# A change to a kernel

A Trainium2 kernel in Tile. Each change is traced through the code before it is run; then its result is given, and at the end why.

## The inputs

The reference program's inputs, by name, type and shape:

~~~text
x: float32 [64, 128, 512]
fside_16xSxS_0: float32 [16, 128, 128]
cond_64: float32 [64, 64]
mask_BxS_bk0: bool [64, 128]
mask_BxS_bf1: bool [64, 128]
L0_cond_g_in: float32 [512]
L0_cond_null_attn_bias: float32 [16]
L0_cond_Wq: float32 [512, 1024]
L0_cond_Wkv: float32 [512, 128]
L0_cond_Wo: float32 [1024, 512]
L0_cond_g_out: float32 [512]
L1_cond_g_norm: float32 [512]
L1_cond_Wq: float32 [512, 1024]
L1_cond_Wkv: float32 [512, 128]
L1_cond_q_scale: float32 [64]
L1_cond_k_scale: float32 [64]
L1_cond_null_attn_bias: float32 [16]
L1_cond_w0: float32 [1, 512]
L1_cond_b0: float32 [512]
L1_cond_g0: float32 [512]
L1_cond_w1: float32 [512, 512]
L1_cond_b1: float32 [512]
L1_cond_g1: float32 [512]
L1_cond_w2: float32 [512, 16]
L1_cond_b2: float32 [16]
L1_cond_Wout: float32 [1024, 512]
L1_cond_g_out: float32 [512]
~~~

## The kernel

This version passes the check below. Parts that the changes do not touch are left out, as marked.

~~~python
from contextlib import ExitStack
import concourse.bass as bass
import concourse.tile as tile
from concourse import mybir
from concourse.masks import make_identity
from concourse._compat import with_exitstack
F32 = mybir.dt.float32
F32R = mybir.dt.float32r
I32 = mybir.dt.int32
U8 = mybir.dt.uint8
AF = mybir.ActivationFunctionType
ALU = mybir.AluOpType
AX = mybir.AxisListType
PSUM = bass.MemoryType.PSUM
P = 128
S = 128
DIM = 512
H = 16
DH = 64
NC = DIM // P
NP = H // 2
NQ = H * DH
WC = 18 * DH
BANKS = (
# ... lines 25 to 27 left out
KEYC = (16 * DH, 0)
VALC = (17 * DH, DH)
QHEADS = (((14, 16),), ((0, 4), (4, 8), (8, 12), (12, 16)))
QCOLS = (((0, 16, 0),), ((0, 16, 2 * DH),))
HQ = S // 2
KC = 3 * HQ
KN = KC + 2
NT = 4
SQ = 32
NS = S // SQ
SCALED = (1, 3)
MB = 2
EPS = 1e-5
NEG = -1e38
BIG = 3e38
NORM2_MIN = 1e-24
ENGINES = {
# ... lines 45 to 50 left out
def tile_two_attention_layers(ctx: ExitStack, tc: tile.TileContext, a, out: bass.AP):
    nc = tc.nc
    x = a["x"]
    B = x.shape[0]
    def pool(name, bufs, **kw):
        return ctx.enter_context(tc.tile_pool(name=name, bufs=bufs, **kw))
    const = pool("const", 1)
    def cons(shape, name, dt=F32):
        return const.tile(shape, dt, tag=name, name=name)
    wts = pool("wts", 1)
    stg = pool("stg", 1)
    p1 = pool("p1", 1)
    p2 = pool("p2", 2)
    p4 = pool("p4", 4)
    ps = pool("s", 5)
    ps_sim = pool("ps_sim", 2, space=PSUM)
    ps_tr = pool("ps_tr", 3, space=PSUM)
# ... lines 68 to 70 left out
    mid = pdr.tile([B, S, DIM], F32, tag="mid", name="mid")
    bias1 = pdr.tile([P, 4, 2, KN], F32, tag="bias1", name="bias1")
    ident = cons([P, P], "ident")
    neghalf = cons([P, 7], "neghalf")
    NB = 2
# ... lines 76 to 82 left out
    nvrow = cons([P, DH], "nvrow")
# ... lines 84 to 91 left out
    def pow_neghalf(t, n):
        nc.gpsimd.tensor_tensor(t, t, neghalf[:, 0:n], ALU.pow)
    def ln_stats(src, root=True):
        st = p4.tile([P, 6], F32, tag="st", name="st")
        nc.vector.bn_stats(st, src)
        mv = p4.tile([P, 2], F32, tag="mv", name="mv")
        nc.vector.bn_aggr(mv, st)
        rs = p4.tile([P, 1], F32, tag="rs", name="rs")
        if root:
            ln_root((mv, rs))
        return mv, rs
    def ln_root(stats):
        mv, rs = stats[0:2]
        nc.gpsimd.tensor_scalar_add(rs, mv[:, 1:2], EPS)
        pow_neghalf(rs, 1)
    def split_lo(lo, src, hi):
        nc.vector.tensor_tensor(lo, src, hi.bitcast(F32), ALU.subtract)
    def in_both(t, row):
        for m in range(2):
            nc.sync.dma_start(out=t[m * DH : (m + 1) * DH, :], in_=row[:, None])
    def null_bias(L):
        t = p1.tile([P, 4, 2], F32, tag=f"nbias{L}", name="nbias")
        rows = a[names[L][5]].rearrange("(g m t) -> m g t", m=2, t=2)
        for m in range(2):
            with nc.allow_non_contiguous_dma(reason="8 biases, once"):
                nc.sync.dma_start(
                    out=t[m * HQ : (m + 1) * HQ], in_=rows[m].partition_broadcast(HQ)
                )
        return t
    def null_halves(L, col):
        hi, lo = nulls[L]
        nc.vector.tensor_copy(hi, col)
        split_lo(lo, col, hi)
    def prep_layer(L, w, raws):
        g_in, Wq, Wkv = (a[n] for n in names[L][0:3])
        def first():
            w["gin"] = p1.tile([P, NC], F32, tag=f"gin{L}", name="gin")
            with nc.allow_non_contiguous_dma(reason="512 gains, once"):
                nc.sync.dma_start(out=w["gin"], in_=g_in.rearrange("(c p) -> p c", p=P))
            w["wh"] = wts.tile([P, NC, WC], F32R, tag=f"wh{L}", name="wh")
            w["wl"] = wts.tile([P, NC, WC], F32R, tag=f"wl{L}", name="wl")
        def load(c):
            cs = slice(c * P, (c + 1) * P)
            raw = w["raw", c] = raws(c)
            for h0, nh, n0 in QCOLS[L]:
                nc.sync.dma_start(
                    out=raw[:, n0 : n0 + nh * DH], in_=Wq[cs, h0 * DH : (h0 + nh) * DH]
                )
            nk_ = 1 if VALC[L] == KEYC[L] + DH else 2
            for n0, k0 in ((KEYC[L], 0), (VALC[L], DH))[0:nk_]:
                width = 2 * DH // nk_
                nc.sync.dma_start(out=raw[:, n0 : n0 + width], in_=Wkv[cs, k0 : k0 + width])
        def high(c, n0=0, n1=WC):
            nc.scalar.activation(
                w["wh"][:, c, n0:n1], w["raw", c][:, n0:n1], AF.Copy,
                scale=w["gin"][:, c : c + 1],
            )
        def low(c, n0=0, n1=WC):
            nc.vector.scalar_tensor_tensor(
                w["wl"][:, c, n0:n1], w["raw", c][:, n0:n1], w["gin"][:, c : c + 1],
                w["wh"][:, c, n0:n1].bitcast(F32), ALU.mult, ALU.subtract,
            )
        return first, load, high, low
    def prep_out(L, w, raws, held):
        Wo = a[names[L][3]].rearrange("(c p) m -> p c m", p=P)
        tags = ("woh", "wol") if L == 0 else ("wh0", "wl0")
        def first():
            for k, part in enumerate(("woh", "wol")):
                w[part] = wts.tile([P, NP, DIM], F32R, tag=tags[k], name=part)
        def load(m):
            w["rawo", m] = raws(m)
            nc.sync.dma_start(out=w["rawo", m], in_=Wo[:, held * m : held * m + held, :])
        def part(hp):
            return w["rawo", hp // held][:, hp % held, :]
        def high(hp):
            if "woh" not in w:
                first()
            nc.scalar.copy(w["woh"][:, hp, :], part(hp))
        def low(hp):
            split_lo(w["wol"][:, hp, :], part(hp), w["woh"][:, hp, :])
        def gain():
            w["gout"] = p1.tile([P, DIM], F32, tag="gout", name="gout")
            nc.sync.dma_start(out=w["gout"], in_=a[names[L][4]].partition_broadcast(P))
# ... lines 175 to 177 left out
    def by_column(t):
        return t.rearrange("p (c k b) -> p c b k", b=2, k=SQ)
    def columns(t):
        return t.rearrange("p (c b k) -> p c b k", b=2, k=SQ)
    def causal():
        both = p1.tile([P, KC + S], F32, tag="yn", name="causal")
# ... lines 184 to 189 left out
        for m in range(2):
            half = slice(m * HQ, (m + 1) * HQ)
            nc.sync.dma_start(out=both[half, 0:HQ], in_=rows[0:HQ, 0:HQ])
            nc.sync.dma_start(out=both[half, HQ:KC], in_=rows[HQ:S, :])
        return both[:, 0:KC]
    def load_bias0(g):
        raw = p1.tile([P, 2, KC], F32, tag=f"o{'hl'[g % 2]}{g // 2}", name="rawb")
        for m in range(2):
            heads = a["fside_16xSxS_0"][4 * g + 2 * m : 4 * g + 2 * m + 2]
            half = slice(m * HQ, (m + 1) * HQ)
            for q, c0, c1 in ((0, 0, HQ), (HQ, HQ, KC)):
                nc.sync.dma_start(
                    out=raw[half, :, c0:c1],
                    in_=heads[:, q : q + HQ, 0 : c1 - c0].rearrange("t q k -> q t k"),
                )
        return raw
    def place_null(out, nb):
        nc.scalar.copy(out[:, :, 0 :: KN - 1], nb[:, :, None].to_broadcast([P, 2, 2]))
    def bias0(raw, hidden, nb, out):
        nc.gpsimd.tensor_tensor(
            raw, raw, hidden[:, None, :].to_broadcast([P, 2, KC]), ALU.add
        )
        for t in range(2):
            nc.scalar.copy(columns(out[:, t, 1 : KC + 1]), by_column(raw[:, t, :]))
        place_null(out, nb)
    def prep_bias1():
        d = {}
        def rows():
            big = wts.tile([P, 7, DIM], F32, tag="wh1", name="rows")
            for n, name in enumerate(("w0", "b0", "g0", "b1", "g1")):
                src = a[f"L1_cond_{name}"]
                if len(src.shape) == 2:
# ... lines 222 to 224 left out
            d["w1"] = wts.tile([P, NC, DIM], F32, tag="wl1", name="w1")
# ... lines 226 to 244 left out
        def null_norm():
            nn = d["nn"] = cons([P, 1], "nn")
            nc.vector.scalar_tensor_tensor(ks2, ks2, 8.0, d["ksc"], ALU.mult, ALU.mult)
            sq = p2.tile([P, DH], F32, tag="sq", name="sq")
            nc.vector.tensor_tensor(sq, nk, nk, ALU.mult)
            nc.vector.tensor_reduce(nn, sq, AX.X, ALU.add)
        def null_root():
            nc.gpsimd.tensor_scalar_max(d["nn"], d["nn"], NORM2_MIN)
            pow_neghalf(d["nn"], 1)
        def null_key():
            col = d["nn"]
            nc.vector.scalar_tensor_tensor(
                col, col, d["q_scale"], d["k_scale"], ALU.mult, ALU.mult
            )
            nc.vector.scalar_tensor_tensor(col, col, 8.0, nkcol, ALU.mult, ALU.mult)
            null_halves(1, col)
        def position():
            posi = d["posi"] = p4.tile([P, 1], I32, tag="posi", name="posi")
            nc.gpsimd.iota(posi, [[0, 1]], base=0, channel_multiplier=1)
        def first():
            d["h"] = p1.tile([P, 2, DIM], F32, tag="work", name="h0")
            h = d["h"][:, 0, :]
            pos = p4.tile([P, 1], F32, tag="pos", name="pos")
            nc.vector.tensor_copy(pos, d["posi"])
            nc.vector.scalar_tensor_tensor(h, d["w0"], pos, d["b0"], ALU.mult, ALU.add)
            d["stats"] = ln_stats(h, root=False)
        def second():
            ps = d["ps"] = ps_tr.tile([P, DIM], F32, tag="tr", name="ps_h1")
            for c in range(NC):
                nc.tensor.matmul(
                    ps, d["hT", 0][:, c, :], d["w1"][:, c, :],
                    start=(c == 0), stop=(c == NC - 1),
                )
        def third():
            d["h"] = p1.tile([P, 2, DIM], F32, tag="work", name="h1")
            h = d["h"][:, 0, :]
            nc.vector.tensor_tensor(h, d["ps"], d["b1"], ALU.add)
            d["stats"] = ln_stats(h, root=False)
        def root():
            ln_root(d["stats"])
        def half(n):
            mv, rs = d["stats"]
            h = d["h"][:, 0, :]
            nc.vector.scalar_tensor_tensor(
                h, h, mv[:, 0:1], d[f"g{n}"], ALU.subtract, ALU.mult
            )
            nc.vector.tensor_scalar(h, h, rs, 0.5, ALU.mult, ALU.mult)
        def tanh():
            nc.scalar.activation(d["h"][:, 1, :], d["h"][:, 0, :], AF.Tanh)
        def silu():
            h, th = (d["h"][:, k, :] for k in range(2))
            nc.vector.scalar_tensor_tensor(h, th, 1.0, h, ALU.add, ALU.mult)
        def turn():
            ps = d["ps"] = ps_tr.tile([P, NC, P], F32, tag="tr", name="ps_hT")
            for c in range(NC):
                nc.tensor.transpose(ps[:, c, :], d["h"][:, 0, c * P : (c + 1) * P], ident)
        def turned(n):
            nc.vector.tensor_copy(d["hT", n], d["ps"])
        def table():
            pst = d["ps"] = ps_tr.tile([H, P], F32, tag="tr", name="ps_table")
            for c in range(NC):
                nc.tensor.matmul(
                    pst, d["w2"][:, c, :], d["hT", 1][:, c, :],
                    start=(c == 0), stop=(c == NC - 1),
                )
        def rows_of_table():
            work = p1.tile([P, 2, DIM], F32, tag="work", name="table")
# ... lines 312 to 314 left out
            scratch = pdr.tile([2, 8, 2 * P], F32, tag="scratch", name="scratch")
# ... lines 316 to 318 left out
            d["raw"] = wts.tile([P, 4, 2, KC], F32, tag="wh1", name="raw_bias")
            for m in range(2):
                half = d["raw"][m * HQ : (m + 1) * HQ].rearrange("p g t c -> p (g t) c")
                for c0, n in ((0, S), (S, HQ)):
                    nc.sync.dma_start(
                        out=half[:, :, c0 : c0 + n],
                        in_=bass.AP(
                            scratch.tensor, scratch.offset + m * 8 * 2 * P + HQ,
                            [[1, HQ], [2 * P, 8], [1, n]],
                        ),
                    )
            d["bias"] = wts.tile([P, 4, 2, KN], F32, tag="wl1", name="bias1")
        def in_order(g):
            for t in range(2):
                nc.scalar.copy(
                    columns(d["bias"][:, g, t, 1 : KC + 1]), by_column(d["raw"][:, g, t, ::-1])
                )
            place_null(d["bias"][:, g], d["nb"][:, g])
            nc.sync.dma_start(out=bias1[:, g], in_=d["bias"][:, g])
        steps = [("", rows), ("", null_norm), ("", null_root), ("", null_key)]
        for n in range(2):
            steps += (
                [("", position), ("DVE", first)] if n == 0
                else [("products", second), ("sums", third)]
            )
            steps += [
                ("", root), ("DVE", half, n), ("ACT", tanh), ("DVE", silu), ("turn", turn),
                ("turned", turned, n),
            ]
        steps += [("products", table), ("sums", rows_of_table)]
        return steps + [("ACT", in_order, m) for m in range(4)]
    mu8s, masked = {}, set()
    def mask_rows(L, b):
        g = b // MB
        if (L, g) not in mu8s:
            mu8 = mu8s[L, g] = p2.tile([P, MB, KC], U8, tag="mu8", name="mu8")
            rows = masks[L][g * MB : (g + 1) * MB]
            nc.sync.dma_start(out=mu8[:, :, HQ:KC], in_=rows.partition_broadcast(P))
            nc.sync.dma_start(out=mu8[:, :, 0:HQ], in_=rows[:, 0:HQ].partition_broadcast(P))
    def mask_row(L, b):
        g = b // MB
        madd = madds[g % 2]
        if (L, g) not in masked:
            masked.add((L, g))
            for k in range(MB):
                nc.gpsimd.tensor_scalar(
                    columns(madd[:, k, 1 : KC + 1]), by_column(mu8s[L, g][:, k]), -NEG, NEG,
                    ALU.mult, ALU.add,
                )
        return madd[:, b % MB, :]
    class Duo:
        def __init__(self, d):
            self.d = d
            self.done = set()
            self.x, self.ps, self.q = {}, {}, {}
        def input(self, part, i):
            if part not in self.x:
                self.x[part] = p1.tile([P, NC, 2, P], F32R, tag=part, name=part)
            return self.x[part][:, :, i, :]
        def direct(self, n, k, chunks=None):
            w = ws[0]
            xh, xl = (self.x[part] for part in ("xh", "xl"))
            passes = ((w["wh"], xh), (w["wl"], xh), (w["wh"], xl))
            steps = chunks or [(4 * k + i) for i in range(4)]
            for i in steps:
                hp, i = divmod(i, 3 * NC)
                c, m = divmod(i, 3)
                if hp == 0 and i == 0:
                    pool_, tag = (
                        (ps_q, "q") if self.d else ((ps_sim, "sim"), (ps_sim, "sim"), (ps_tr, "tr"), (ps_y, "y"))[n]
                    )
                    self.ps[n] = pool_.tile([P, 2 - n // 3, 2, P], F32, tag=tag, name="pqT")
                lhs, rhs = passes[m]
                e = (2 * n + hp) * P
                nc.tensor.matmul(
                    self.ps[n][:, hp, :, :], lhs[:, c, e : e + P], rhs[:, c, :, :],
                    start=(i == 0 and (hp == 0 or chunks is None)),
                    stop=(i == 3 * NC - 1 and (hp == 1 - n // 3 or chunks is None)),
                )
        def queries(self, n):
            if n not in self.q:
                self.q[n] = [
                    p1.tile([P, 2, 2, 2, HQ], F32R, tag=f"qT{part}{n}", name="qT")
                    for part in "hl"
                ]
            return self.q[n]
        def parts(self, n):
            for t in self.queries(n):
                yield t.rearrange("p b f m r -> p m (b f) r")[:, 0 : 2 - n // 3]
            yield self.ps[n].rearrange("p m b (f r) -> p m (b f) r", r=HQ)
        def direct_high(self, n):
            hi, _, src = self.parts(n)
            nc.scalar.copy(hi, src)
        def direct_low(self, n):
            hi, lo, src = self.parts(n)
            split_lo(lo, src, hi)
    class Batch:
        def __init__(self, L, b, t):
            self.L, self.b, self.t = L, b, t
            self.w = ws[L]
            self.src = (x if L == 0 else mid)[b]
            self.done = set()
            self.duo = duos[b // 2] if L == 0 else None
            self.ps, self.rn = {}, {}
            self.q, self.pt_q, self.rows = {}, {}, {}
            self.sim, self.s, self.tt, self.turned = {}, {}, {}, {}
            self.pT, self.av, self.oh, self.ol = {}, {}, {}, {}
        def load(self, tag=None):
            self.x = p2.tile([P, DIM], F32, tag=tag or "x", name="x")
            nc.sync.dma_start(out=self.x, in_=self.src)
            if not tag:
                self.load_mask()
        def load_mask(self):
            mask_rows(self.L, self.b)
        def reload(self):
            self.xr = p2.tile([P, DIM], F32, tag="xr", name="xr")
            nc.sync.dma_start(out=self.xr, in_=self.src)
        def stats(self):
            self.st_x = ln_stats(self.x, root=False)
        def root(self):
            ln_root(self.st_x)
            mv, rs = self.st_x
            self.shift = p4.tile([P, 1], F32, tag="shift", name="shift")
            nc.gpsimd.tensor_scalar(self.shift, mv[:, 0:1], rs, -1.0, ALU.mult, ALU.mult)
        def norm(self):
            xn = p2.tile([P, DIM], F32, tag="xn", name="xn")
            o, i = xn, self.x
            if self.t > 3:
                o = o.rearrange("p (c b k) -> p c b k", c=NC, b=NS)
                i = i.rearrange("p (c k b) -> p c b k", c=NC, b=NS)
            nc.scalar.activation(o, i, AF.Identity, bias=self.shift, scale=self.st_x[1])
            self.x = xn
        def turn_x(self):
            if self.t < 4:
                pt = ps_tr.tile([P, NC, P], F32, tag="tr", name="pt_x")
                for c in range(NC):
                    nc.tensor.transpose(pt[:, c, :], self.x[:, c * P : (c + 1) * P], ident)
                self.xT = pt.rearrange("p c (i q) -> p i c q", q=SQ)
                return
            tt = self.tt["x"] = p2.tile([P, NS, NC, SQ], F32, tag="tt", name="tt")
            nc.vector.transpose(
                tt.rearrange("p b c i -> p c b i"),
                self.x.rearrange("p (c b k) -> p c b k", c=NC, b=NS),
            )
        def send_x(self):
            if self.t > 3:
                self.turned["x"] = pdr.tile(
                    [NS, P, NC * SQ], F32, tag=f"turnedx{self.t % 2}", name="turned"
                )
                nc.sync.dma_start(
                    out=self.turned["x"].rearrange("i (k b) n -> (i k) b n", b=NS),
                    in_=self.tt["x"].rearrange("p b c i -> p b (c i)"),
                )
        def fetch_x(self):
            if self.t > 3:
                self.xT = p1.tile([P, NS, NC, SQ], F32, tag="xT", name="xT")
                nc.sync.dma_start(
                    out=self.xT.rearrange("p i c q -> p i (c q)"),
                    in_=self.turned["x"].rearrange("i p n -> p i n"),
                )
        def input(self, part):
            if self.duo:
                return self.duo.input(part, self.b % 2)
            return p1.tile([P, NC, P], F32R, tag=part, name=part)
        def norm_high(self):
            self.xh = self.input("xh")
            nc.scalar.copy(self.by_square(self.xh), self.xT)
        def norm_low(self):
            self.xl = self.input("xl")
            engine = nc.vector if self.t < 4 else nc.gpsimd
            engine.tensor_tensor(
                self.by_square(self.xl), self.xT, self.by_square(self.xh).bitcast(F32),
                ALU.subtract,
            )
        def project(self, n, k, steps=None, columns=None):
# ... lines 494 to 498 left out
            for i in steps or range(e * k, e * k + e):
                if n not in self.ps:
                    self.ps[n] = ps_q.tile([P, nn], F32, tag="q", name="pq")
                lhs, rhs = passes[i % 3]
                c = i // 3
                nc.tensor.matmul(
                    self.ps[n][:, c0:c1], lhs[:, c, :], rhs[:, c, n0 + c0 : n0 + c1],
                    start=(i == 0), stop=(i == 3 * NC - 1),
                )
        def first_query(self, n):
            h0, h1 = QHEADS[self.L][n]
            return BANKS[self.L][n][1] - (h1 - h0) * DH if self.L else 0
        def take(self, n):
# ... lines 512 to 514 left out
            if self.L == 0:
                self.rows[n] = p1.tile([P, (h1 - h0) * DH], F32, tag="q0", name="q")
# ... lines 517 to 519 left out
            if n == 0:
                cols = [KEYC[1]] + cols
                self.rn = p4.tile([P, H + 1], F32, tag="rn", name="rn")
            rn = self.norms(n)
            for k, c in enumerate(cols):
                sq = p2.tile([P, DH], F32, tag="sq", name="sq")
# ... lines 526 to 528 left out
        def norms(self, n):
            h0, h1 = QHEADS[1][n]
            return self.rn[:, h0 + (n > 0) : h1 + 1]
        def power(self, n):
            rn = self.norms(n)
            nc.gpsimd.tensor_scalar_max(rn, rn, NORM2_MIN)
            pow_neghalf(rn, rn.shape[1])
        def part(self, columns, n, width):
            e = columns[self.L] - BANKS[self.L][n][0]
            return self.ps[n][:, e : e + width]
        def value(self):
            self.v = p4.tile([P, DH], F32, tag="v", name="v")
            nc.vector.tensor_tensor(self.v, self.part(VALC, 0, DH), nvrow, ALU.subtract)
        def early_value(self):
            self.ve = p4.tile([P, DH], F32, tag="ve", name="ve")
            nc.sync.dma_start(out=self.ve[HQ:S], in_=self.v[0:HQ])
        def key(self):
            self.mx, self.den = (
                p4.tile([P, 4, 2, 2], F32, tag=name, name=name) for name in ("mx", "den")
            )
            self.rd = p4.tile([P, 4, 2, 3], F32, tag="rd", name="rd")
            self.kd = p1.tile([P, 2, DH], F32, tag="kd", name="kd")
            k2 = self.part(KEYC, 0, DH)[:, None, :].to_broadcast([P, 2, DH])
            if self.L == 0:
                nc.vector.tensor_scalar_mul(self.kd, k2, DH**-0.5)
            else:
                nc.vector.scalar_tensor_tensor(
                    self.kd, k2, self.rn[:, 0:1],
                    ks2[:, None, :].to_broadcast([P, 2, DH]), ALU.mult, ALU.mult,
                )
        def scale(self, n):
            h0, h1 = QHEADS[1][n]
            nh = h1 - h0
            e = self.first_query(n)
            rn = self.rn[:, 1 + h0 : 1 + h1]
            self.rows[n] = p1.tile([P, nh * DH], F32, tag=("q0", "q1")[n % 2], name="q")
            nc.vector.tensor_tensor(
                self.rows[n].rearrange("p (h d) -> p h d", d=DH),
                self.ps[n][:, e:].rearrange("p (h d) -> p h d", d=DH),
                rn[:, :, None].to_broadcast([P, nh, DH]),
                ALU.mult,
            )
        def key_T(self):
            self.pk = ps_tr.tile([P, P], F32, tag="tr", name="pt_k")
            nc.tensor.transpose(self.pk, self.kd.rearrange("p t d -> p (t d)"), ident)
        def key_parts(self, t):
            half = slice(t * DH, (t + 1) * DH)
            for k in (self.kh, self.kl):
                yield columns(k[half, t, 1 : S + 1])
            yield by_column(self.pk[half, :])
        def null_part(self, t, k):
            if self.b < NB:
                half = slice(t * DH, (t + 1) * DH)
                to = (self.kh, self.kl)[k][half, t, 0 :: S + 1]
                (nc.vector.tensor_copy if k else nc.scalar.copy)(
                    to, nulls[self.L][k][half].to_broadcast([DH, 2])
                )
        def key_high(self):
            self.kh, self.kl = kbh[self.t % NB], kbl[self.t % NB]
            for t in range(2):
                hi, _, src = self.key_parts(t)
                nc.scalar.copy(hi, src)
                self.null_part(t, 0)
        def key_low(self):
            for t in range(2):
                hi, lo, src = self.key_parts(t)
                split_lo(lo, src, hi)
                self.null_part(t, 1)
        def query_T(self, n):
            m = (QHEADS[self.L][n][1] - QHEADS[self.L][n][0]) // 2
            pt = self.pt_q[n] = ps_tr.tile([P, m, P], F32, tag="tr", name="pt_q")
            for k in range(m):
                nc.tensor.transpose(pt[:, k, :], self.rows[n][:, k * P : (k + 1) * P], ident)
        def query_parts(self, n):
            if self.L == 0:
                for t in self.duo.queries(3):
                    yield t[:, self.b % 2, :, 1, :]
                yield self.pt_q[n].rearrange("p m (f r) -> p (m f) r", r=HQ)
                return
            if n not in self.q:
                part = "hl"[self.t % 2]
                self.q[n] = p1.tile([P, 2, 2, 2, HQ], F32R, tag=f"qT{part}{n}", name="qT")
            for k in range(2):
                yield self.q[n][:, k].rearrange("p f m r -> p m f r")
            yield self.pt_q[n].rearrange("p m (f r) -> p m f r", r=HQ)
        def query_high(self, n):
            hi, _, src = self.query_parts(n)
            nc.scalar.copy(hi, src)
        def query_low(self, n):
            hi, lo, src = self.query_parts(n)
            split_lo(lo, src, hi)
        def mask(self):
            self.mrow = mask_row(self.L, self.b)
        def bias_mask(self, g):
            s = self.s[g] = ps.tile([P, 2, KN], F32, tag="s", name="s")
            nc.gpsimd.tensor_tensor(
                s, self.w["bias", g], self.mrow[:, None, :].to_broadcast([P, 2, KN]), ALU.add,
            )
        def query(self, g, f):
            for k in range(2):
                t = self.duo.q[g][k][:, self.b % 2, f] if self.L == 0 else self.q[g][:, k, f]
                yield t.rearrange("p m r -> p (m r)")
        def logits(self, g):
            sim = self.sim[g] = ps_sim.tile([P, 2 * (KN + 2)], F32, tag="sim", name="sim")
            for f in range(2):
                qh, ql = self.query(g, f)
                kh, kl = (k[:, :, 0 : HQ * (f + 1) + 2] for k in (self.kh, self.kl))
                o = self.of_half(sim, f)
                nc.tensor.matmul(o, qh, kh, start=True, stop=False)
                nc.tensor.matmul(o, qh, kl, start=False, stop=False)
                nc.tensor.matmul(o, ql, kh, start=False, stop=True)
        def of_half(self, sim, f):
            o = sim[:, 0 : 2 * (HQ + 2)] if f == 0 else sim[:, 2 * (HQ + 2) :]
            return o.rearrange("p (t k) -> p t k", t=2)
        def keys(self, f):
            return slice((HQ + 1) * f, HQ + 1 + f * (S + 1))
        def peak(self, g):
            for f in range(2):
                for t in range(2):
                    s = self.s[g][:, t, self.keys(f)]
                    nc.vector.tensor_tensor_reduce(
                        s, self.of_half(self.sim[g], f)[:, t, f : (HQ + 1) * (f + 1)], s, -1.0,
                        BIG, ALU.add, ALU.min, self.mx[:, g, t, f : f + 1],
                    )
        def exps(self, g):
            for f in range(2):
                for t in range(2):
                    s = self.s[g][:, t, self.keys(f)]
                    nc.scalar.activation(
                        s, s, AF.Exp, bias=self.mx[:, g, t, f : f + 1], scale=-1.0,
                        accum_out=self.den[:, g, t, f : f + 1],
                    )
        def recip(self, g):
            den, rd = self.den[:, g], self.rd[:, g]
            nc.vector.reciprocal(rd[:, :, 0:1], den[:, :, 0:1])
            nc.vector.reciprocal(rd[:, :, 1:3], den[:, :, 1:2].to_broadcast([P, 2, 2]))
        def by_scale(self, g):
            return self.L == 1 and g in SCALED
        def weigh_scaled(self, g):
            if self.by_scale(g):
                for f in range(2):
                    for t in range(2):
                        s = self.s[g][:, t, 1 + f * HQ : 1 + HQ + f * S]
                        nc.scalar.activation(s, s, AF.Copy, scale=self.rd[:, g, t, f : f + 1])
        def weigh(self, g):
            if not self.by_scale(g):
                s = self.s[g][:, :, 1 : KC + 1].rearrange("p t (c k) -> p t c k", k=HQ)
                nc.gpsimd.tensor_tensor(
                    s, s, self.rd[:, g, :, :, None].to_broadcast([P, 2, 3, HQ]), ALU.mult
                )
        def turn(self, g):
            h, e = divmod(g, 2)
            if h not in self.tt:
                self.tt[h] = p2.tile([P, 6, 2, 2, SQ], F32, tag="tt", name="tt")
            nc.vector.transpose(
                self.tt[h][:, :, e].rearrange("p b t i -> p t b i"),
                self.s[g][:, :, 1 : KC + 1].rearrange("p t (b k) -> p t b k", k=SQ),
            )
        def send(self, h):
            self.turned[h] = pdr.tile(
                [3, P, 2, 4 * SQ], F32, tag=f"turned{h}{self.t % 2}", name="turned"
            )
            nc.sync.dma_start(
                out=self.turned[h].rearrange("c p b n -> p c (b n)"),
                in_=self.tt[h].rearrange("p (c b) g t i -> p c (b g t i)", b=2),
            )
        def fetch(self, h):
            if not self.pT:
                self.pT["early"] = p1.tile([P, 4, 4 * SQ], F32, tag="pTe", name="pTe")
            self.pT[h] = p1.tile([P, 4, 4 * SQ], F32, tag=f"pT{h}", name="pT")
            early = self.pT["early"][h * HQ : (h + 1) * HQ]
            for c, to in ((0, early), (1, self.pT[h][0:HQ]), (2, self.pT[h][HQ:S])):
                nc.sync.dma_start(
                    out=to,
                    in_=self.turned[h][c].rearrange("(i k) b n -> (k b) i n", i=NS),
                )
        def product(self, h, f, v, w):
            for t in range(2):
                nc.tensor.matmul(
                    self.av[h][t * DH : (t + 1) * DH, :, f, :], v,
                    w.rearrange("p (m i) (g t q) -> p t g m i q", m=2, t=2, q=SQ)[:, t]
                    .rearrange("p g m i q -> p g (m i) q"),
                    start=True, stop=True,
                )
        def values(self, h):
            self.av[h] = ps_tr.tile([P, 4, 2, HQ], F32, tag="tr", name="av")
            self.product(h, 1, self.v, self.pT[h])
        def values_early(self):
            for h, v in enumerate((self.v, self.ve)):
                half = slice(h * HQ, (h + 1) * HQ)
                self.product(h, 0, v[half], self.pT["early"][half])
        def by_square(self, o):
            return o.rearrange("p c (i q) -> p i c q", q=SQ)
        def values_high(self, h):
            self.oh[h] = p1.tile([P, 4, 2, HQ], F32R, tag=f"oh{h}", name="oh")
            nc.scalar.activation(self.oh[h], self.av[h], AF.Identity, bias=nvcol)
        def values_low(self, h):
            self.ol[h] = p1.tile([P, 4, 2, HQ], F32R, tag=f"ol{h}", name="ol")
            nc.vector.scalar_tensor_tensor(
                self.ol[h], self.av[h], nvcol, self.oh[h].bitcast(F32), ALU.add, ALU.subtract
            )
        def output(self, c):
            w = self.w
            if c == 0:
                self.y = ps_y.tile([P, DIM], F32, tag="y", name="y")
            oh, ol = (
                o[c // 4][:, c % 4].rearrange("p f r -> p (f r)") for o in (self.oh, self.ol)
            )
            for k, (lhs, rhs) in enumerate(((oh, w["woh"]), (oh, w["wol"]), (ol, w["woh"]))):
                nc.tensor.matmul(
                    self.y, lhs, rhs[:, c, :],
                    start=(c == 0 and k == 0), stop=(c == NP - 1 and k == 2),
                )
        def out_stats(self):
            self.st = ln_stats(self.y, root=False)
        def out_root(self):
            ln_root(self.st)
        def out_norm(self):
            self.yn = p1.tile([P, DIM], F32, tag="yn", name="yn")
            nc.vector.scalar_tensor_tensor(
                self.yn, self.y, self.st[0][:, 0:1], self.w["gout"], ALU.subtract, ALU.mult
            )
        def residual(self):
            nc.vector.scalar_tensor_tensor(
                self.xr, self.yn, self.st[1], self.xr, ALU.mult, ALU.add
            )
        def store(self):
            nc.sync.dma_start(out=(mid if self.L == 0 else out)[self.b], in_=self.xr)
# ... lines 757 to 759 left out
    def do(item, step):
        if step not in item.done:
            item.done.add(step)
            name, *args = step
            getattr(item, name)(*args)
    def begin():
        w = ws[0]
        raw = wts.tile([P, NC, WC], F32, tag="wh1", name="raw")
        rawo = wts.tile([P, NP, DIM], F32, tag="wl1", name="rawo")
        first, load, high, low = prep_layer(0, w, lambda c: raw[:, c, :])
        outs = prep_out(0, w, lambda m: rawo[:, 4 * m : 4 * m + 4, :], 4)
        duo, pair, more = duos[0], items[0][0:2], items[0][2:4]
        def do_all(which, *steps):
            for step in steps:
                for b in which:
                    do(b, (step,))
        def load_x(which, tag):
            for b in which:
                b.load(tag)
                b.done.add(("load",))
        load_x(pair, "x")
        load(0)
        first()
        nc.sync.dma_start(out=nk, in_=a["cond_64"][0].partition_broadcast(P))
        load(1)
# ... lines 785 to 791 left out
        nb = null_bias(0)
        nc.sync.dma_start(out=nvrow, in_=a["cond_64"][1].partition_broadcast(P))
        hidden = causal()
        rawb = [load_bias0(g) for g in range(4)]
        outs["first"]()
        for m in range(2):
            outs["load"](m)
        nc.gpsimd.memset(neghalf, -0.5)
        sq = p2.tile([P, DH], F32, tag="sq", name="sq")
# ... lines 801 to 813 left out
        def direct(n, *steps):
            duo.direct(n, None, [
                3 * NC * hp + 3 * c + m for hp in range(2 - n // 3) for c, m in steps
            ])
        half = NC // 2
        for m in ((0,), (1, 2)):
            for c in range(half):
                for n in range(NT):
                    direct(n, *((c, k) for k in m))
        do_all(more, "stats", "root", "norm")
        for n in range(NT):
            direct(n, *((c, m) for c in range(half, NC) for m in range(3)))
            for k in range(6 - 3 * (n // 3)):
                duo.done.add(("direct", n, k))
# ... lines 828 to 846 left out
        for g in range(4):
            w["bias", g] = wts.tile([P, 2, KN], F32, tag=f"bias{g}", name="bias0")
            bias0(rawb[g], hidden, nb[:, g], w["bias", g])
        return outs
    STEPS = (
        (
# ... lines 853 to 884 left out
            (3.86796, 0, ("weigh", 1)), (3.87293, 0, ("turn", 1)), (3.87790, 0, ("send", 0)),
            (3.88287, 0, ("fetch", 0)), (3.88785, 0, ("bias_mask", 2)),
            (3.89282, 0, ("logits", 2)), (3.89779, 0, ("peak", 2)), (3.90276, 0, ("exps", 2)),
            (3.90773, 0, ("recip", 2)), (3.91271, 0, ("weigh", 2)), (3.91768, 0, ("turn", 2)),
            (3.92265, 0, ("bias_mask", 3)), (3.92762, 0, ("logits", 3)),
            (3.93260, 0, ("peak", 3)), (3.93757, 0, ("exps", 3)), (3.94254, 0, ("recip", 3)),
            (3.94751, 0, ("weigh", 3)), (3.95249, 0, ("turn", 3)), (3.95746, 0, ("send", 1)),
            (3.96243, 0, ("fetch", 1)), (3.96740, 0, ("values", 0)),
            (3.97238, 0, ("values", 1)), (3.97735, 0, ("values_early",)),
            (3.98232, 0, ("values_high", 0)), (3.98729, 0, ("values_low", 0)),
            (3.99227, 0, ("values_high", 1)), (3.99724, 0, ("values_low", 1)),
            (4.00221, 0, ("output", 0)), (4.00718, 0, ("output", 1)),
            (4.01215, 0, ("output", 2)), (4.01713, 0, ("output", 3)),
            (4.02210, 0, ("output", 4)), (4.02707, 0, ("output", 5)),
            (4.03204, 0, ("output", 6)), (4.03702, 0, ("output", 7)),
# ... lines 900 to 912 left out
            (4.19613, 1, ("weigh", 1)), (4.20110, 1, ("turn", 1)), (4.20608, 1, ("send", 0)),
            (4.21105, 1, ("fetch", 0)), (4.21602, 1, ("bias_mask", 2)),
            (4.22099, 1, ("logits", 2)), (4.22597, 1, ("peak", 2)), (4.23094, 1, ("exps", 2)),
            (4.23591, 1, ("recip", 2)), (4.24088, 1, ("weigh", 2)), (4.24586, 1, ("turn", 2)),
            (4.25083, 1, ("bias_mask", 3)), (4.25580, 1, ("logits", 3)),
            (4.26077, 1, ("peak", 3)), (4.26575, 1, ("exps", 3)), (4.27072, 1, ("recip", 3)),
            (4.27569, 1, ("weigh", 3)), (4.28066, 1, ("turn", 3)), (4.28564, 1, ("send", 1)),
            (4.29061, 1, ("fetch", 1)), (4.29558, 1, ("values", 0)),
            (4.30055, 1, ("values", 1)), (4.30552, 1, ("values_early",)),
            (4.31050, 1, ("values_high", 0)), (4.31547, 1, ("values_low", 0)),
            (4.32044, 1, ("values_high", 1)), (4.32541, 1, ("values_low", 1)),
            (4.33039, 1, ("output", 0)), (4.33536, 1, ("output", 1)),
            (4.34033, 1, ("output", 2)), (4.34530, 1, ("output", 3)),
            (4.35028, 1, ("output", 4)), (4.35525, 1, ("output", 5)),
            (4.36022, 1, ("output", 6)), (4.36519, 1, ("output", 7)),
# ... lines 928 to 931 left out
        (
# ... lines 933 to 956 left out
            (7.74818, ("weigh", 1)), (7.75636, ("turn", 1)), (7.76455, ("send", 0)),
            (7.77273, ("fetch", 0)), (7.78091, ("bias_mask", 2)), (7.78909, ("logits", 2)),
            (7.79727, ("peak", 2)), (7.80545, ("exps", 2)), (7.81364, ("recip", 2)),
            (7.82182, ("weigh_scaled", 2)), (7.83000, ("weigh", 2)), (7.83818, ("turn", 2)),
            (7.84636, ("bias_mask", 3)), (7.85455, ("logits", 3)), (7.86273, ("peak", 3)),
            (7.87091, ("exps", 3)), (7.87909, ("recip", 3)), (7.88727, ("weigh_scaled", 3)),
            (7.89545, ("weigh", 3)), (7.90364, ("turn", 3)), (7.91182, ("send", 1)),
            (7.92000, ("fetch", 1)), (7.92818, ("values", 0)), (7.93636, ("values", 1)),
            (7.94455, ("values_early",)), (7.95273, ("values_high", 0)),
            (7.96091, ("values_low", 0)), (7.96909, ("values_high", 1)),
            (7.97727, ("values_low", 1)), (7.98545, ("output", 0)), (7.99364, ("output", 1)),
            (8.00182, ("output", 2)), (8.01000, ("output", 3)), (8.01818, ("output", 4)),
            (8.02636, ("output", 5)), (8.03455, ("output", 6)), (8.04273, ("output", 7)),
            (8.05091, ("out_stats",)), (8.05909, ("out_norm",)), (8.06727, ("out_root",)),
            (8.07545, ("reload",)), (8.08364, ("residual",)), (8.09182, ("store",)),
        ),
    )
    OUT_STEPS = (
# ... lines 975 to 988 left out
    SPAN = (32.5, 17.0)
    START = (0, B // 2 * SPAN[0] + 106.105)
    ROOM = 0.0
    plan = []
    def at(L, time, f, *args):
        plan.append((START[L] + time, f, *args))
    for d, duo in enumerate(duos):
        for time, i, step in STEPS[0]:
            at(0, (d + time) * SPAN[0], do, duo if i < 0 else items[0][2 * d + i], step)
    for b, item in enumerate(items[1]):
        for time, step in STEPS[1]:
            at(1, (b + time) * SPAN[1], do, item, step)
    with tc.manual_schedule(engines=ENGINES):
# ... lines 1002 to 1004 left out
        def with_room(time, steps):
            for kind, f, *args in steps:
                if kind in ("turn", "products"):
                    time += (ROOM - time) % SPAN[0]
                else:
                    time += 0.01 if kind in ("turned", "sums") else 5
                at(0, time, f, *args)
            return time
        time = with_room(5 * SPAN[0], prep_bias1())
        first, load, high, low = prep_layer(
            1, ws[1], lambda c: stg.tile([P, WC], F32, tag="stage", name="raw")
        )
        steps = [("", first)]
        for c in range(NC):
            steps += [
# ... lines 1020 to 1023 left out
        def rawo(m):
            held, tag = (p1, "work") if m % 2 else (stg, "stage")
            return held.tile([P, 2, DIM], F32, tag=tag, name="rawo")
        outs1 = prep_out(1, ws[1], rawo, 2)
        for m in range(2):
            at(0, time, outs1["load"], m)
        def bias(g):
            ws[1]["bias", g] = wts.tile([P, 2, KN], F32, tag=f"bias{g}", name="bias")
            nc.sync.dma_start(out=ws[1]["bias", g], in_=bias1[:, g])
# ... lines 1033 to 1037 left out
_INS = [
# ... lines 1039 to 1045 left out
def kernel(**inputs):
# ... lines 1047 to 1053 left out
    for name in _INS:
        arr = _np.ascontiguousarray(inputs[name])
        arrays[f"in_{name}_dram"] = arr
        args[name] = nc.dram_tensor(
            f"in_{name}_dram", arr.shape, _mybir.dt.from_np(arr.dtype), kind="ExternalInput"
        ).ap()
    out = nc.dram_tensor(
# ... lines 1061 to 1067 left out
~~~

## The check

Each version is built for the chip and then run in the instruction-level simulator with its race detector on. The run must end, and the outputs must be finite and agree with the reference within bounds. A version can fail by a data race, a semaphore race, a deadlock, NaN or inf, wrong values, a read of memory that it has not written, or a refusal by the build. The simulator fills memory that was never written with NaN and refuses most reads of bytes that still belong to an earlier tile. Tile gives a tile its slot at its first write; tiles of one tag take their slots in the order in which the code first writes them, while other ready work may be reordered; a deadlock over slots is found when the kernel is built.

## Change 1, to the kernel above

~~~diff
--- before.py
+++ after.py
@@ -702,21 +702,24 @@
                     out=to,
                     in_=self.turned[h][c].rearrange("(i k) b n -> (k b) i n", i=NS),
                 )
-        def product(self, h, f, v, w):
-            for t in range(2):
-                nc.tensor.matmul(
-                    self.av[h][t * DH : (t + 1) * DH, :, f, :], v,
-                    w.rearrange("p (m i) (g t q) -> p t g m i q", m=2, t=2, q=SQ)[:, t]
-                    .rearrange("p g m i q -> p g (m i) q"),
-                    start=True, stop=True,
-                )
-        def values(self, h):
-            self.av[h] = ps_tr.tile([P, 4, 2, HQ], F32, tag="tr", name="av")
-            self.product(h, 1, self.v, self.pT[h])
-        def values_early(self):
-            for h, v in enumerate((self.v, self.ve)):
-                half = slice(h * HQ, (h + 1) * HQ)
-                self.product(h, 0, v[half], self.pT["early"][half])
+        def values(self):
+            self.av = [ps_tr.tile([P, 4, 2, HQ], F32, tag="tr", name="av") for h in range(2)]
+            lower, upper = slice(0, HQ), slice(HQ, S)
+            early = self.pT["early"]
+            for sets in (
+                ((0, 1, self.v, self.pT[0], lower), (1, 1, self.v, self.pT[1], upper)),
+                ((1, 1, self.v, self.pT[1], lower), (0, 1, self.v, self.pT[0], upper)),
+                ((0, 0, self.v, early, lower), (1, 0, self.ve, early, upper)),
+            ):
+                first = sets[0][0:2] == (0, 1)
+                for h, f, v, w, half in sets:
+                    for t in range(2):
+                        nc.tensor.matmul(
+                            self.av[h][t * DH : (t + 1) * DH, :, f, :], v[half],
+                            w[half].rearrange("p (m i) (g t q) -> p t g m i q", m=2, t=2, q=SQ)
+                            [:, t].rearrange("p g m i q -> p g (m i) q"),
+                            start=first, stop=not first,
+                        )
         def by_square(self, o):
             return o.rearrange("p c (i q) -> p i c q", q=SQ)
         def values_high(self, h):
@@ -889,8 +892,7 @@
             (3.92265, 0, ("bias_mask", 3)), (3.92762, 0, ("logits", 3)),
             (3.93260, 0, ("peak", 3)), (3.93757, 0, ("exps", 3)), (3.94254, 0, ("recip", 3)),
             (3.94751, 0, ("weigh", 3)), (3.95249, 0, ("turn", 3)), (3.95746, 0, ("send", 1)),
-            (3.96243, 0, ("fetch", 1)), (3.96740, 0, ("values", 0)),
-            (3.97238, 0, ("values", 1)), (3.97735, 0, ("values_early",)),
+            (3.96243, 0, ("fetch", 1)), (3.97238, 0, ("values",)),
             (3.98232, 0, ("values_high", 0)), (3.98729, 0, ("values_low", 0)),
             (3.99227, 0, ("values_high", 1)), (3.99724, 0, ("values_low", 1)),
             (4.00221, 0, ("output", 0)), (4.00718, 0, ("output", 1)),
@@ -917,8 +919,7 @@
             (4.25083, 1, ("bias_mask", 3)), (4.25580, 1, ("logits", 3)),
             (4.26077, 1, ("peak", 3)), (4.26575, 1, ("exps", 3)), (4.27072, 1, ("recip", 3)),
             (4.27569, 1, ("weigh", 3)), (4.28066, 1, ("turn", 3)), (4.28564, 1, ("send", 1)),
-            (4.29061, 1, ("fetch", 1)), (4.29558, 1, ("values", 0)),
-            (4.30055, 1, ("values", 1)), (4.30552, 1, ("values_early",)),
+            (4.29061, 1, ("fetch", 1)), (4.30055, 1, ("values",)),
             (4.31050, 1, ("values_high", 0)), (4.31547, 1, ("values_low", 0)),
             (4.32044, 1, ("values_high", 1)), (4.32541, 1, ("values_low", 1)),
             (4.33039, 1, ("output", 0)), (4.33536, 1, ("output", 1)),
@@ -961,8 +962,7 @@
             (7.84636, ("bias_mask", 3)), (7.85455, ("logits", 3)), (7.86273, ("peak", 3)),
             (7.87091, ("exps", 3)), (7.87909, ("recip", 3)), (7.88727, ("weigh_scaled", 3)),
             (7.89545, ("weigh", 3)), (7.90364, ("turn", 3)), (7.91182, ("send", 1)),
-            (7.92000, ("fetch", 1)), (7.92818, ("values", 0)), (7.93636, ("values", 1)),
-            (7.94455, ("values_early",)), (7.95273, ("values_high", 0)),
+            (7.92000, ("fetch", 1)), (7.93636, ("values",)), (7.95273, ("values_high", 0)),
             (7.96091, ("values_low", 0)), (7.96909, ("values_high", 1)),
             (7.97727, ("values_low", 1)), (7.98545, ("output", 0)), (7.99364, ("output", 1)),
             (8.00182, ("output", 2)), (8.01000, ("output", 3)), (8.01818, ("output", 4)),
~~~

### Trace

**Step 1. Hunks.**
- Hunk 1: `product`, `values(h)` and `values_early` become one `values()`. It allocates both `av` tiles (pool `ps_tr`, tag `"tr"`, `[P, 4, 2, HQ]` F32). The f=1 product is split into a `lower` (0:64) and an `upper` (64:128) contraction half, and the flags become `start=first, stop=not first`. It reads `self.v`, `self.ve`, `self.pT[0]`, `self.pT[1]`, `self.pT["early"]`.
- Hunk 2: layer 0, batch 0 of the pair: three steps become `("values",)` at 3.97238.
- Hunk 3: layer 0, batch 1: the same at 4.30055.
- Hunk 4: layer 1: the same at 7.93636.

**Step 2. Geometry of `av`.** 4·2·64 = 512 fp32 = 2048 bytes per partition, so each tile is one whole bank. Call the banks A (`av[0]`) and B (`av[1]`). Column = c·128 + f·64 + r, so f=0 owns columns 0–63, 128–191, 256–319, 384–447, and f=1 owns the rest. t=0 writes partitions 0–63 (quadrants 0, 1) and t=1 writes 64–127 (quadrants 2, 3).

**Step 3. The loop by hand.** `first = sets[0][0:2] == (0, 1)` is True for set 1 `(0,1)`, False for set 2 `(1,1)`, False for set 3 `(0,0)`.

| # | bank | f | t | rows | start | stop |
|---|---|---|---|---|---|---|
| 1, 2 | A | 1 | 0, 1 | lower | T | F |
| 3, 4 | B | 1 | 0, 1 | upper | T | F |
| 5, 6 | B | 1 | 0, 1 | lower | F | T |
| 7, 8 | A | 1 | 0, 1 | upper | F | T |
| 9, 10 | A | 0 | 0, 1 | lower | F | T |
| 11, 12 | B | 0 | 0, 1 | upper | F | T |

**Step 4. Does matmul 2 clear the bits of matmul 1's open group?** The Trainium skill, page "PSUM — Partial Sum Buffer", states that a first matmul clears the written-bits, not the data, over the whole bank on only the quadrants it writes. It warns that two open groups in one bank × quadrant cannot both start. Matmul 1 clears A quadrants 0–1 and matmul 2 clears A quadrants 2–3, which are disjoint. Matmuls 3 and 4 do likewise in B. No later matmul has `start`, so 5–8 find their bits set and add.

**Step 5. Is the f=1 sum complete?** A, t=0: matmul 1 gives `v[0:64]ᵀ·pT[0][0:64]`, matmul 7 adds `v[64:128]ᵀ·pT[0][64:128]`. B, t=0: matmul 3 gives the upper half of `pT[1]`, matmul 5 the lower. Together they equal the former 128-row product up to fp32 summation order. The `rearrange` touches only the free axis, so slicing `w[half]` first changes the partitions alone.

**Step 6. Do the f=0 matmuls, with `start=False`, add onto stale data?** The bank held an earlier `"tr"` tile, so its bytes are stale. Matmuls 1–2 cleared the bits over all 512 columns of A, and 3–4 over B. A strided output sets bits only on the columns it addresses, and matmuls 1–8 address f=1 columns only. The f=0 bits are therefore clear at 9–12, which overwrite. The operands match the old `values_early`: h=0 takes `v[lower]`, `early[lower]`; h=1 takes `ve[upper]`, `early[upper]`. Whether the builder accepts `start=False, stop=True` on columns no group opened is not shown by the printed lines, and the verdict does not rest on it.

**Step 7. Are all operand bytes written?** `value` writes all of `self.v`. `early_value` writes `self.ve[HQ:S]`, the only half read. `fetch(h)` writes `early[h*HQ:(h+1)*HQ]`, `self.pT[h][0:HQ]` and `self.pT[h][HQ:S]`. Both fetches are planned before `values` (3.88287 and 3.96243 before 3.97238; 4.21105 and 4.29061 before 4.30055; 7.77273 and 7.92000 before 7.93636). Stationary and moving operands both lie in SBUF and start on the same partition, 0 or 64. The output is 4·64 = 256 columns, inside one bank. `values_high` and `values_low` index `self.av[h]`, which works on the list, and every byte they read is written by 1–12.

**Step 8. Slots.** `ps_tr` has 3 slots. `av[0]` is first written at matmul 1 and `av[1]` at matmul 3, in code order. Both are released after `values_low` at 3.98729 and 3.99724, and those readers need no further `"tr"` slot. No other step is planned between 3.96243 and 3.98232 in the printed rows, so merging moves no allocation past another. Rows of `STEPS` are partly left out. PSUM use is unchanged.

**Step 9. Row tiles on TensorE.** The operands' start partition selects the row tile: `lower` is row 0, `upper` is row 64. The Trainium skill, page "PSUM — Partial Sum Buffer", states that different row tiles may not access one bank at the same time, that software has to synchronise them, and that two such writes into one bank × quadrant raise the collision error or give wrong sums. Tile gives two TensorE instructions queue order only, with no semaphore between them.

- Before the change, A received full 128-row matmuls and then row tile 0 only; B received full matmuls and then row tile 64 only. Neither bank saw two different 64-row tiles.
- After it, B gets 3, 4 from row tile 64 and then 5, 6 from row tile 0. Matmuls 3 and 5 both write B, partitions 0–63, the same f=1 columns. Matmuls 4 and 6 do the same on partitions 64–127.
- A gets 1, 2 (row 0), 7, 8 (row 64), 9, 10 (row 0). Matmuls 7 and 9 share quadrants 0–1. B again changes tile between 6 and 11.

**Step 10. Does queue order close it?** The Trainium skill, page "TensorE: Matmul & The Clock Gate", states that matmuls start and end in program order, but that matmuls in distinct array tiles run concurrently, starting about 4 ns apart. Matmuls 3, 4 and 5 sit at tile positions (64,0), (64,64) and (0,0), all distinct, and each streams 256 columns. Matmul 5 shares position (0,0) with matmul 1, so it follows 1. Matmul 3 started only a few ns after 1, and nothing makes 5 await the end of 3 or of 4, its direct neighbour in the same bank. The same holds for 9 against 7, since 9's position was last used by 5. The first trip has the further wait on `fetch(1)` data before matmul 3, which separates 1–2 from 3 but leaves 3, 4, 5, 6 back to back. `values()` holds no wait between the sets for an earlier matmul. The interleaving of banks puts one instruction between the conflicting pair, which is spacing and not ordering.

**Step 11. Removed waits.** Tile derives the semaphores from the accesses, so the readers `values_high` and `values_low` still wait for the matmuls into their bank. The waits on the fetch DMAs move to the matmuls that read each half. Nothing is lost across engines.

**Step 12. Forecast.** Values, written-bits, operand coverage and slots all close (steps 4–8, 11). A fault stays open: unordered writes from two row tiles into one PSUM bank, first met in the first `values` call at matmuls 3–4 against 5–6 in bank B. It is present on every schedule, because it lies in the fixed order of one function. A builder refusal of the flags in step 6 would come earlier, but nothing printed supports it. The version is expected to fail with a PSUM bank conflict reported as a data race.

Verdict before the run: it fails with a data race (chance of passing: 25 in 100).

### Result

The version failed with a data race.

~~~text
PsumBankConflict: PSUM bank conflict (core 0): PE WRITE(av_586) and the earlier PE WRITE(av_586) both use PSUM bank 4, partitions 0-31, and nothing orders them: the earlier instruction is PE instruction #153 and engine PE is only synchronized with PE instructions through #150. PSUM collision: two Tensor Engine matmuls from different row tiles (stationary operands at SBUF partitions 64 and 0, tiling mode 64x64) write the same PSUM bank quadrant (partitions 0-63 and 0-63) without ordering. The PE array runs different row tiles of one tiling mode concurrently; on trn2 this is NRT error 1004 (PSUM_COLLISION) at 4 or more fp32 columns per matmul and silently wrong sums at 1-2 columns.
Prior Instruction I-589 :  PE Matmult wait:S[DMAHW7_49]>=160 out=[dt.float32@av_586_set+64:[[512, 64], [128, 4], [1, 64]]] in=[dt.float32@pT_581_set+32768:[[512, 64], [64, 2], [128, 4], [1, 32]], dt.float32@v_398_set+4096:[[64, 64], [1, 64]]] start_tensor_calc=True stop_tensor_calc=False tile_size=(64, 64) tile_position=(64, 0) 
Current Instruction I-591 :  PE Matmult wait:S[DMAHW6_49]>=160 out=[dt.float32@av_586_set+64:[[512, 64], [128, 4], [1, 64]]] in=[dt.float32@pT_581_set:[[512, 64], [64, 2], [128, 4], [1, 32]], dt.float32@v_398_set:[[64, 64], [1, 64]]] start_tensor_calc=False stop_tensor_calc=True tile_size=(64, 64) tile_position=(0, 0) 
~~~

## Why change 1 failed

Another version passed the same check. Against the failing version (the hunks that bear on the fault; one other is left out):

~~~diff
--- before.py
+++ after.py
@@ -537,11 +537,16 @@
             e = columns[self.L] - BANKS[self.L][n][0]
             return self.ps[n][:, e : e + width]
         def value(self):
-            self.v = p4.tile([P, DH], F32, tag="v", name="v")
-            nc.vector.tensor_tensor(self.v, self.part(VALC, 0, DH), nvrow, ALU.subtract)
+            self.v = p4.tile([P, 2, DH], F32, tag="v", name="v")
+            for f in range(2):
+                half = slice(f * HQ, (f + 1) * HQ)
+                nc.vector.tensor_tensor(
+                    self.v[half, f], self.part(VALC, 0, DH)[half], nvrow[half], ALU.subtract
+                )
         def early_value(self):
-            self.ve = p4.tile([P, DH], F32, tag="ve", name="ve")
-            nc.sync.dma_start(out=self.ve[HQ:S], in_=self.v[0:HQ])
+            for f in range(2):
+                here, there = (slice(k * HQ, (k + 1) * HQ) for k in (f, 1 - f))
+                nc.sync.dma_start(out=self.v[there, f], in_=self.v[here, f])
         def key(self):
             self.mx, self.den = (
                 p4.tile([P, 4, 2, 2], F32, tag=name, name=name) for name in ("mx", "den")
@@ -693,32 +698,23 @@
                 in_=self.tt[h].rearrange("p (c b) g t i -> p c (b g t i)", b=2),
             )
         def fetch(self, h):
-            if not self.pT:
-                self.pT["early"] = p1.tile([P, 4, 4 * SQ], F32, tag="pTe", name="pTe")
-            self.pT[h] = p1.tile([P, 4, 4 * SQ], F32, tag=f"pT{h}", name="pT")
-            early = self.pT["early"][h * HQ : (h + 1) * HQ]
-            for c, to in ((0, early), (1, self.pT[h][0:HQ]), (2, self.pT[h][HQ:S])):
-                nc.sync.dma_start(
-                    out=to,
-                    in_=self.turned[h][c].rearrange("(i k) b n -> (k b) i n", i=NS),
-                )
+            if h == 0:
+                self.pT = p1.tile([P, 3, 4, 4 * SQ], F32, tag="pT", name="pT")
+            nc.sync.dma_start(
+                out=self.pT[h * HQ : (h + 1) * HQ].rearrange("p c i n -> p (c i) n"),
+                in_=self.turned[h].rearrange("c (i k) b n -> (k b) (c i) n", i=NS),
+            )
         def values(self):
             self.av = [ps_tr.tile([P, 4, 2, HQ], F32, tag="tr", name="av") for h in range(2)]
-            lower, upper = slice(0, HQ), slice(HQ, S)
-            early = self.pT["early"]
-            for sets in (
-                ((0, 1, self.v, self.pT[0], lower), (1, 1, self.v, self.pT[1], upper)),
-                ((1, 1, self.v, self.pT[1], lower), (0, 1, self.v, self.pT[0], upper)),
-                ((0, 0, self.v, early, lower), (1, 0, self.ve, early, upper)),
-            ):
-                first = sets[0][0:2] == (0, 1)
-                for h, f, v, w, half in sets:
+            for c in (1, 2, 0):
+                for h in range(2):
+                    half = slice(h * HQ, (h + 1) * HQ)
+                    w = self.pT[half, c].rearrange("p (m i) (g t q) -> p t g m i q", m=2, t=2, q=SQ)
                     for t in range(2):
                         nc.tensor.matmul(
-                            self.av[h][t * DH : (t + 1) * DH, :, f, :], v[half],
-                            w[half].rearrange("p (m i) (g t q) -> p t g m i q", m=2, t=2, q=SQ)
-                            [:, t].rearrange("p g m i q -> p g (m i) q"),
-                            start=first, stop=not first,
+                            self.av[h][t * DH : (t + 1) * DH, :, c > 0, :], self.v[half, c > 1],
+                            w[:, t].rearrange("p g m i q -> p g (m i) q"),
+                            start=c < 2, stop=c != 1,
                         )
         def by_square(self, o):
             return o.rearrange("p c (i q) -> p i c q", q=SQ)
~~~

The change splits each f=1 product into `lower` and `upper` halves that accumulate into one `av` tile. The operands' start partition picks the row tile. I-589 is the `(1, 1, self.v, self.pT[1], upper)` matmul at t=0: `v` offset 4096 = 64·64, tile (64, 0). I-591 is its `lower` partner at tile (0, 0). Both write `av_586` at +64, partitions 0–63, bank 4, 4·64 = 256 columns. Each waits only on a DMA semaphore, and PE is synchronized through #150 while I-589 is #153.

The rule comes from the message and from the Trainium skill, page "PSUM — Partial Sum Buffer": two row tiles of one tiling mode must not write one bank × quadrant unordered. In the original, `values_early` sent its two row tiles to different banks, and the f=1 matmuls used all 128 rows.

The passing version cures it. `fetch` puts all three chunks of `h` in `self.pT[h * HQ : (h + 1) * HQ]`, `value` and `early_value` place both key halves of `v` on both partition halves, and `values` reads only `half` for `self.av[h]`. Each bank sees one row tile, which also removes the trace's other pairs.

A chip would be harmed: when the writes overlap, 256 columns gives error 1004 (not run).

The trace in hindsight. The forecast was right. Step 9 decided it: matmuls 3 and 5 are I-589 and I-591.

Step 10 has false statements. "Leaves 3, 4, 5, 6 back to back": I-591 carries its own wait, `S[DMAHW6_49]>=160`, because the halves of `pT[1]` arrive by separate DMAs; that wait does not order it after I-589. "The interleaving of banks puts one instruction between": the instruction between 3 and 5 is 4, the t=1 matmul in the same bank. Step 10 is also wrong to tie the wait on `fetch(1)` data to the first trip: every `values` call reads a newly fetched `pT[1]`, so with I-589's wait `S[DMAHW7_49]>=160` nothing shows that matmul 3 starts a few ns after 1.

The result settles step 6's doubt only for the build, which accepted the flags: the run stopped before matmuls 9–12. The value claims of steps 5 and 6 stay unconfirmed, since the run failed on the conflict. Step 8 rested on partly left-out `STEPS` rows.

To carry over. When a matmul's contraction is split into operand slices that start on different partitions, list the row tile and the bank × quadrant of every resulting matmul. Two row tiles of one tiling mode that write the same bank × quadrant are not ordered by queue order, nor were they here by the DMA waits.
